# Transformer layer with windowed and pooled attention and top-2 mixture of experts

A Trainium2 kernel in raw Bass, and a series of changes to it. Each change is traced through the code, then its result is given.

The kernel runs one layer over two sequences of 1024 rows, with the tensor, scalar and vector engines each walking their own part of one shared `SCHEDULE` list under explicit semaphores. Attention runs as 8 units of 4 heads: the tensor engine fills three rotating score banks, the scalar engine applies `Exp` into a ring of five `prob` tiles, and the vector engine masks those tiles. The `out` matmuls then add windowed and pooled values into `bank[3 + u % 2]`, eight blocks of 64 columns per unit, and the `norm` step copies the sums and the softmax denominators out. Counting semaphores such as `score_full`, `exp_done`, `mask_done`, `out_done` and `norm_done` order the engines and guard the reuse of each buffer and bank. A gated expert stage with staged weight loads follows.

## The inputs

The reference program's inputs, by name, type and shape:

~~~text
L0_attn_x: float32 [2, 1024, 128]
L0_attn_W_attn: float32 [128, 384]
L0_attn_b_attn: float32 [384]
L0_attn_W_proj: float32 [128, 128]
L0_attn_b_proj: float32 [128]
L0_ffn_Wg: float32 [8, 128]
L0_ffn_W1: float32 [8, 512, 128]
L0_ffn_b1: float32 [8, 512]
L0_ffn_Wo: float32 [128, 256]
L0_ffn_bo: float32 [128]
~~~

## The kernel

This version passes the check below. Parts that the changes do not touch are left out, as marked.

~~~python
import concourse.bass as bass
from concourse import mybir
from contextlib import ExitStack
F32 = mybir.dt.float32
F32R = mybir.dt.float32r
U32 = mybir.dt.uint32
ALU = mybir.AluOpType
ACT = mybir.ActivationFunctionType
AX = mybir.AxisListType
P = 128
B, T, C = 2, 1024, 128
H, DH = 16, 8
WIN, POOLED, LEVELS = 64, 8, 4
NB = T // WIN
GH = 4
NG = H // GH
UNITS = B * NG
LK = LEVELS * POOLED
TT = T // P
SLOTS = 3
HR = GH * DH
VC = HR + GH
SR = SLOTS * HR
E, HID = 8, 256
TOPK = 2
LN_EPS, GATE_EPS = 1e-5, 1e-9
QSCALE = 1.0 / float(DH) ** 0.5
PAD = WIN
C_IDENT = 0
C_BAND = C_IDENT + P
C_POOLW = C_BAND + WIN
C_DEN = C_POOLW + 1
C_IOTA = C_DEN + GH
C_SPREAD = C_IOTA + E
C_HEAD = C_SPREAD + P
C_COLS = C_HEAD + GH
def shape_constants(np):
    c = np.zeros((P, C_COLS), np.float32)
    c[:, C_IDENT:C_IDENT + P] = np.eye(P)
    key, qry = np.arange(P)[:, None], np.arange(WIN)[None, :]
    c[:, C_BAND:C_BAND + WIN] = np.where((key > qry) & (key <= qry + WIN), np.finfo(np.float32).max, 0.0)
    weight = POOLED * 2.0 ** ((np.arange(P) % LK) // POOLED)
    c[:, C_POOLW] = weight
    for j in range(GH):
        c[j * LK:(j + 1) * LK, C_DEN + j] = weight[:LK]
    c[:, C_IOTA:C_IOTA + E] = np.arange(E)
    c[0:H, C_SPREAD:C_SPREAD + C] = np.arange(C)[None, :] // DH == np.arange(H)[:, None]
    for r in range(SR + 2 * GH):
        c[r, C_HEAD + r % GH] = 1.0
    return c
def weights_by_input(np, inputs):
    def paired(w, bias):
        rows = np.array(w, np.float32)
        rows[C - 1] = bias
        last = np.array(np.broadcast_to(w[C - 1], w.shape), np.float32)
        last[C - 1] = 0.0
        return rows, last
    def by_row(w):
        w = np.array(w, np.float32)
        for t in range(2):
            part = w[..., t * C:(t + 1) * C]
            part[...] = part.reshape(part.shape[:-1] + (NG, GH, DH)).swapaxes(-1, -2).reshape(part.shape).copy()
        return w
    wqkv, wqkv_last = paired(by_row(inputs["L0_attn_W_attn"]), by_row(inputs["L0_attn_b_attn"]))
    w1, w1_last = paired(np.asarray(inputs["L0_ffn_W1"]).transpose(2, 0, 1).reshape(C, E * 2 * HID), np.asarray(inputs["L0_ffn_b1"]).reshape(-1))
    wg, wg_last = paired(np.asarray(inputs["L0_ffn_Wg"]).T, 0.0)
    wo = np.asarray(inputs["L0_ffn_Wo"]).T.reshape(2, P, C).transpose(1, 0, 2)
# ... lines 68 to 72 left out
GENERAL = {"xT", "qk", "kp", "v", "pv", "guard", "shiftT", "spread", "proj", "x2T", "gatelog", "hidT", "y"}
ACT_LAST = {"v", "hidT"}
ACT_FIRST = {"xT", "qk", "kp", "x2T"}
LAG = 3
GUARD_AT = [2, 0, 0, 5, 3, 1, 0]
HEADS_AT = {(u, (5 if u == NG - 1 else 6) + j): [(u + 2, j)] for u in range(UNITS - 2) if u + 2 != NG for j in range(GH)}
HEADS_AT.update({(NG - 1, 0): [(NG, 0), (NG, 1)], (NG - 1, 1): [(NG, 2), (NG, 3)]})
HEADS_BY_DVE = [("heads", 0, 2), ("heads", 0, 3)]
SPU = 2 + NB // 2
def schedule():
# ... lines 83 to 87 left out
    def mask():
        s.append(("mask",) + unmasked.pop(0))
    def attend():
        u, k = local.pop(0)
        s.append(("out", u, k))
        if k % 4 == 1:
            s.extend(norms)
            norms.clear()
        if k % 4 == 3:
            norms.append(("values", u, k // 4))
        if k == NB // 2 - 1:
            norms.append(("norm", u))
# ... lines 100 to 149 left out
    for t in range(B * TT):
        for e in range(E):
            s.append(("hidden", t, e))
            s += beside.get((t, e), [])
            if t and e == 5:
                s.append(("hidT", t - 1))
            if t and e == 7:
                s.append(("y", t - 1))
    return s + [("hidT", B * TT - 1), ("y", B * TT - 1)]
SCHEDULE = schedule()
GEN = [s for s in SCHEDULE if s[0] in GENERAL]
GEN_AT = {s: n for n, s in enumerate(GEN)}
GEN_BANKS = 3
SCORE_BANKS = 3
HID_BANKS = 5
P_RING = 5
SIG_RING, TMP_RING = 3, 5
LAST_BY_PE = 2
LAST_EXPERTS = [(B * TT - 1, e) for e in range(E - LAST_BY_PE, E)]
STAGES = 3
LN_TILES = TT // 2
def build(nc, x_d, wqkv_d, wproj_d, bproj_d, wg_d, w1_d, wo_d, bo_d, const_d, out_d):
    ctx = ExitStack()
    with ctx:
        def sb(name, shape, dt=F32):
            return ctx.enter_context(nc.sbuf_tensor(name, shape, dt))
        def sem(name):
            return ctx.enter_context(nc.semaphore(name))
        const = sb("const", [P, C_COLS])
        ident = const[:, C_IDENT:C_IDENT + P]
        band = const[:, C_BAND:C_BAND + WIN]
        xres = sb("xres", [P, B * TT, C])
        xnorm = sb("xnorm", [P, B * TT, C])
# ... lines 183 to 223 left out
        w1_stage = [sb("w1_stage", [P, 2, 2 * HID]), sb("w1_stage2", [P, 2, 2 * HID]), xnorm[:, 0:TT, :].rearrange("p (n t) c -> p n (t c)", n=2)]
        w1T_hi = qmk[0][:, :, :].rearrange("p a (b n) -> p (a b) n", b=2)
        w1T_lo = arena[:, :, :].rearrange("p a (b n) -> p (a b) n", b=2)
        woT = sb("woT", [P, 2, C])
# ... lines 228 to 233 left out
        gidx = sb("gidx", [P, TT, 8], U32)
        gidx_f = sb("gidx_f", [P, TT, TOPK])
        gexp = sb("gexp", [P, TT, E])
        gsel = sb("gsel", [P, 2, TT, E])
        gsum = sb("gsum", [P, 4, TT])
        comb = sb("comb", [P, B * TT, E])
        csum = sb("csum", [P, B * TT])
        ring = [work[:, i * HID:(i + 1) * HID] for i in range(SIG_RING + TMP_RING + 4)]
        sig, gtmp = ring[0:SIG_RING], ring[SIG_RING:SIG_RING + TMP_RING]
        gacc = ring[SIG_RING + TMP_RING:SIG_RING + TMP_RING + 2]
        hidT = [r.rearrange("p (a q) -> p a q", a=2) for r in ring[SIG_RING + TMP_RING + 2:]]
        ybias = sb("ybias", [P, C])
        yout = [sb(f"yout{i}", [P, C]) for i in range(2)]
        bank = [ctx.enter_context(nc.psum_tensor(f"bank{i}", [P, 512], F32)) for i in range(8)]
        def gen_bank(step):
            return bank[5 + GEN_AT[step] % GEN_BANKS]
        x_in = [sem(f"x_in{b}") for b in range(3)]
        const_in, wqkv_in, late_in = sem("const_in"), sem("wqkv_in"), sem("late_in")
        w1_in = [sem(f"w1_in{i}") for i in range(STAGES)]
        mask_done = sem("mask_done")
        xt_ready = sem("xt_ready")
        den_in, rden_ready, rden_in = sem("den_in"), sem("rden_ready"), sem("rden_in")
        zero_ready = sem("zero_ready")
        ones_ready = sem("ones_ready")
        heads_ready = sem("heads_ready")
        wqkv_ready = sem("wqkv_ready")
        gen_full = sem("gen_full")
        gen_hi = sem("gen_hi")
        gen_dve = sem("gen_dve")
        gen_act = sem("gen_act")
        veps_ready, rstd_ready, nmr_ready = sem("veps_ready"), sem("rstd_ready"), sem("nmr_ready")
        xn_ready, ln2_ready = sem("xn_ready"), sem("ln2_ready")
        xb_ready = sem("xb_ready")
# ... lines 267 to 274 left out
        pks_in = sem("pks_in")
        score_full, exp_done, out_done, norm_done, vaug_ready = (sem(n) for n in ("score_full", "exp_done", "out_done", "norm_done", "vaug_ready"))
        w1_whole, w1_high, w1_ready = sem("w1_whole"), sem("w1_high"), sem("w1_ready")
        wg_ready = sem("wg_ready")
        gsub_ready, gexp_ready = sem("gsub_ready"), sem("gexp_ready")
        hid_full, sig_done, hid_done, acc_done = (sem(n) for n in ("hid_full", "sig_done", "hid_done", "acc_done"))
        out_sent = [sem(f"out_sent{i}") for i in range(2)]
        dve_step, pool_step = sem("dve_step"), sem("pool_step")
        def wait_gen_done(eng, step):
            kind = step[0] in ACT_LAST
            n = sum((s[0] in ACT_LAST) == kind for s in GEN[:GEN_AT[step] + 1])
            eng.wait_ge(gen_act if kind else gen_dve, n)
        def wait_gen_full(eng, step):
            eng.wait_ge(gen_full, GEN_AT[step] + 1)
        def wait_gen_hi(eng, step):
            eng.wait_ge(gen_hi, sum(s[0] in ACT_FIRST for s in GEN[:GEN_AT[step] + 1]))
        def wait_unit_loads(eng, u, *sems):
            for pair, n in sems:
                eng.wait_ge(pair[u % 2], 16 * n * (u // 2 + 1))
        def pv_part(eng, bk, ci, j):
            src = slice(ci * LK, (ci + 1) * LK)
            out = vpool[j * LK:(j + 1) * LK, ci:NB:4, :, j * DH:(j + 1) * DH]
            val = bk[src, :].rearrange("p (c g x) -> p c g x", c=4, g=NG)[:, :, :, j * DH:(j + 1) * DH]
            weight = const[src, C_POOLW:C_POOLW + 1]
            if ci >= 2:
                return eng.activation(out, val, ACT.Copy, scale=weight)
            return eng.tensor_scalar(out, val, weight, None, ALU.mult)
        def head_columns(eng, u, j):
            eng.wait_ge(pks_in, 48 * (u + 1))
            if u >= 2:
                eng.wait_ge(score_full, (u - 2) * SPU + 2)
            out = pkm[u % 2][0:SR, :, j, :]
            src = pks[:, :].bitcast(F32).rearrange("p (c k) -> p c k", k=LK)
            mine = const[0:SR, C_HEAD + j:C_HEAD + j + 1]
            if ("heads", u, j) in HEADS_BY_DVE:
                eng.tensor_scalar(out, src, mine, None, ALU.mult).then_inc(pkm_ready, 1)
            else:
                eng.activation(out, src, ACT.Copy, scale=mine).then_inc(pkm_ready, 1)
        PV_PARTS = [(ci, j) for ci in range(2) for j in range(GH)]
        QST, KST, QMK, SHIFT = (qst_in, 3), (kst_in, 3), (qmk_in, 4), (shift_in, 2)
        block = ctx.enter_context(nc.Block())
        @block.sync
        def _(sp):
            xv = x_d.rearrange("b (t p) c -> b p t c", p=P)
            sp.dma_start(xres[:, 0:TT // 2, :], xv[0, :, 0:TT // 2, :]).then_inc(x_in[0], 16)
            sp.dma_start(xres[:, TT // 2:TT, :], xv[0, :, TT // 2:TT, :]).then_inc(x_in[1], 16)
            sp.dma_start(const[:, :], const_d).then_inc(const_in, 16)
            sp.dma_start(xres[:, TT:2 * TT, :], xv[1]).then_inc(x_in[2], 16)
            sp.dma_start(wproj[:, :], wproj_d).then_inc(late_in, 16)
# ... lines 324 to 327 left out
            def move(dst, src):
                return sp.dma_start(dst.bitcast(F32), src.bitcast(F32))
            def load_w1(n):
                sp.dma_start(w1_stage[n % STAGES][:, :, :], w1_d[:, n]).then_inc(w1_in[n % STAGES], 16)
            def load_queries(u):
                b, g, s = u // NG, u % NG, u % 2
                rows = slice(g * HR, (g + 1) * HR)
                wait_gen_done(sp, ("qk", b, 0, 1))
                if u >= 2:
                    sp.wait_ge(score_full, (u - 2) * SPU + 2)
                    wait_unit_loads(sp, u - 2, QMK)
                for n, src in enumerate((q_hi, q_hi, q_lo)):
                    move(qst[s][n * HR:(n + 1) * HR, :], src[rows, :]).then_inc(qst_in[s], 16)
            def load_pooled(u):
                b, g, s = u // NG, u % NG, u % 2
                rows = slice(g * HR, (g + 1) * HR)
                if u:
                    sp.wait_ge(pkm_ready, GH * u)
                wait_gen_done(sp, ("kp", b))
                for n, src in enumerate((kpool_hi, kpool_lo, kpool_hi)):
                    move(pks[n * HR:(n + 1) * HR, :], src[rows, :]).then_inc(pks_in, 16)
            def load_stacks(u):
                load_queries(u)
                load_pooled(u)
            def load_keys(u):
                g, s = u % NG, u % 2
                rows = slice(g * HR, (g + 1) * HR)
                wait_gen_done(sp, ("qk", u // NG, 1, 1))
                if u >= 2:
                    sp.wait_ge(score_full, (u - 1) * SPU)
                for n, src in enumerate((k_hi, k_lo, k_hi)):
                    move(kst[s][n * HR:(n + 1) * HR, PAD:], src[rows, :]).then_inc(kst_in[s], 16)
            def load_head_queries(u):
                s = u % 2
                wait_unit_loads(sp, u, QST)
                if u < 2:
                    sp.wait_ge(zero_ready, 2 * u + 2)
                for j in range(GH):
                    move(qmk[s][j:SR:GH, j, :], qst[s][j:SR:GH, :]).then_inc(qmk_in[s], 16)
            def load_local(u):
                load_keys(u)
                load_head_queries(u)
            def load_shift(u):
                s = u % 2
                wait_gen_done(sp, ("shiftT", u))
                move(qmk[s][SR:SR + 2, :, :], nshiftT[:, :]).then_inc(shift_in[s], 16)
                move(qst[s][SR:SR + 2 * GH, :], nshiftT[:, :]).then_inc(shift_in[s], 16)
            def load_denominators(b):
                sp.wait_ge(norm_done, NG * (b + 1))
                for g in range(NG):
                    sp.dma_start(dcomp[g * HR:(g + 1) * HR, :], denom[g * HR:g * HR + GH, :]).then_inc(den_in, 16)
            def load_reciprocals(b):
                sp.wait_ge(rden_ready, b + 1)
                sp.dma_start(rden, dcomp[:, :]).then_inc(rden_in, 16)
# ... lines 382 to 420 left out
        def _(gp):
            steps = [0]
            def then(ins):
                steps[0] += 1
                ins.then_inc(pool_step, 1)
                gp.wait_ge(pool_step, steps[0])
            then(gp.memset(nhalf[:, :], -0.5))
            def rstd_of(n):
                cols = slice(LN_TILES * (n % 2), LN_TILES * (n % 2 + 1))
                gp.wait_ge(veps_ready, n + 1)
                gp.tensor_tensor(rstd[:, cols], veps[:, cols], nhalf[:, cols], ALU.pow).then_inc(rstd_ready, 1)
                if n >= 2 * B:
                    gp.wait_ge(rstd_ready, n + 1)
                    then(gp.tensor_tensor(nmr[:, cols], mv[:, cols, 0], rstd[:, cols], ALU.mult))
                    gp.tensor_scalar(nmr[:, cols], nmr[:, cols], -1.0, None, ALU.mult).then_inc(nmr_ready, 1)
            def add_bproj(b):
                gp.wait_ge(xn_ready, 2 * (b + 1))
                gp.wait_ge(late_in, 80)
                gp.tensor_tensor(xres[:, b * TT:(b + 1) * TT, :], xres[:, b * TT:(b + 1) * TT, :],
                                 bproj_b[:, :].unsqueeze(1).broadcast_to([P, TT, C]), ALU.add).then_inc(xb_ready, 1)
            def values_of(hu):
                u, h = hu // 2, hu % 2
                b, g = u // NG, u % NG
# ... lines 444 to 446 left out
                if hu >= 2:
                    gp.wait_ge(out_done, 4 * (hu - 1))
                half = NB // 2
                for j in range(GH):
# ... lines 451 to 453 left out
            def blank_keys(i):
                then(gp.memset(kst[i][:, 0:PAD].bitcast(F32), 0.0))
                gp.memset(kst[i][SR:SR + 2, :].bitcast(F32), 1.0).then_inc(zero_ready, 1)
                gp.wait_ge(zero_ready, 2 * i + 1)
            def blank_queries(i):
                gp.memset(qmk[i][:, :, :].bitcast(F32), 0.0).then_inc(zero_ready, 1)
                gp.wait_ge(zero_ready, 2 * i + 2)
            gp.memset(xnorm[:, :, C - 1:C], 1.0).then_inc(ones_ready, 1)
# ... lines 462 to 478 left out
            def whole_w1(n):
                st = w1_stage[n % STAGES]
                gp.wait_ge(w1_in[n % STAGES], 16 * (n // STAGES + 1))
                gp.tensor_tensor(st[:, 0, :], st[:, 0, :], st[:, 1, :], ALU.subtract).then_inc(w1_whole, 1)
# ... lines 483 to 506 left out
        def _(act):
# ... lines 508 to 514 left out
            for step in SCHEDULE:
# ... lines 516 to 536 left out
                elif kind == "v":
                    _, b, n = step
                    wait_gen_full(act, step)
                    if b:
                        act.wait_ge(vaug_ready, UNITS)
                    full = gen_bank(step)[:, :].rearrange("p (w c) -> p w c", w=4)
                    act.activation(vwin[:, 8 * n + 1:8 * n + 8:2, :], full, ACT.Copy)
                    act.activation(vwin[WIN:P, 8 * n:8 * n + 7:2, :], full[0:WIN], ACT.Copy)
                    k = 4 if n == 0 else 3
                    act.activation(vwin[0:WIN, 8 * n + 2:8 * n + 2 * k + 1:2, :], full[WIN:P, 0:k, :], ACT.Copy).then_inc(gen_act, 1)
                elif kind == "w1":
                    n = step[1]
# ... lines 549 to 572 left out
                elif kind == "score":
                    _, u, i = step
                    act.wait_ge(score_full, sc + 1)
                    if i < 2:
                        if u >= 2:
                            act.wait_ge(out_done, 8 * (u - 1))
                        act.activation(probp[u % 2][:, 8 * i:8 * (i + 1), :],
                                       bank[sc % SCORE_BANKS][:, :].rearrange("p (c q) -> p c q", q=WIN), ACT.Exp).then_inc(exp_done, 1)
                    else:
                        if lo >= P_RING:
                            act.wait_ge(out_done, lo - P_RING + 1)
                        act.activation(prob[lo % P_RING][:, :, :, :],
                                       bank[sc % SCORE_BANKS][:, :].rearrange("p (c j q) -> p c j q", c=2, j=GH), ACT.Exp).then_inc(exp_done, 1)
                        lo += 1
                    sc += 1
                elif kind == "norm":
# ... lines 589 to 594 left out
                    for e in range(2):
                        blocks = ob[:, :].rearrange("p (k q) -> p k q", q=WIN)
                        act.activation(by_parity[0][g * HR:(g + 1) * HR, :, e, :], blocks[64 * e:64 * e + HR], ACT.Copy)
                        ins = act.activation(by_parity[1][g * HR:g * HR + GH, :, e, :], blocks[64 * e + HR:64 * e + VC], ACT.Copy)
                    ins.then_inc(norm_done, 1)
                elif kind == "gate" and step[2] == 0:
                    act.wait_ge(gsub_ready, step[1] + 1)
                    act.activation(gexp[:, :, :], gexp[:, :, :], ACT.Exp).then_inc(gexp_ready, 1)
                elif kind == "hidden":
                    act.wait_ge(hid_full, hn + 1)
                    if hn == 0:
                        act.wait_ge(out_done, 8 * UNITS)
                    if hn >= SIG_RING:
                        act.wait_ge(hid_done, hn - SIG_RING + 1)
                    act.activation(sig[hn % SIG_RING][:, :], bank[hn % HID_BANKS][:, HID:2 * HID], ACT.Sigmoid).then_inc(sig_done, 1)
                    hn += 1
                elif kind == "hidT":
# ... lines 612 to 618 left out
        def _(dve):
            steps = [0]
            def then(ins):
                steps[0] += 1
                ins.then_inc(dve_step, 1)
                dve.wait_ge(dve_step, steps[0])
            def statistics(tiles):
                done = lns[0] - 1
                if done > 0:
                    dve.wait_ge(xn_ready, min(done, 2 * B))
                if done > 2 * B:
                    dve.wait_ge(ln2_ready, done - 2 * B)
                o = LN_TILES * (lns[0] % 2)
                for i, t in enumerate(tiles):
# ... lines 633 to 639 left out
            def normalise(tiles):
                o = LN_TILES * (lns[1] % 2)
                lns[1] += 1
                dve.wait_ge(rstd_ready, lns[1])
                for i, t in enumerate(tiles):
                    ins = dve.tensor_scalar(xnorm[:, t, 0:C - 1], xres[:, t, 0:C - 1], mv[:, o + i, 0:1], rstd[:, o + i:o + i + 1], ALU.subtract, ALU.mult)
                return ins
            def tiles_of(b, n):
                return range(b * TT + 4 * n, b * TT + 4 * n + 4)
            lns = [0, 0]
            def weights():
                dve.wait_ge(wqkv_in, 16)
                then(dve.tensor_tensor(wqkv[:, 0, :], wqkv[:, 0, :], wqkv[:, 1, :], ALU.subtract))
                then(dve.tensor_copy(wqkv_hi[:, :], wqkv[:, 0, :]))
                dve.tensor_tensor(wqkv_lo[:, :], wqkv[:, 0, :], wqkv_hi[:, :].bitcast(F32), ALU.subtract).then_inc(wqkv_ready, 1)
            def weight_columns():
                then(dve.tensor_copy(vpool[:, :, :, HR:VC].rearrange("p c g d -> p (c g) d"),
                                     const[:, C_DEN:C_DEN + GH].unsqueeze(1).broadcast_to([P, NB * NG, GH])))
            def gate(b, part):
                tiles = slice(b * TT, (b + 1) * TT)
                if part == 0:
                    wait_gen_done(dve, ("gatelog", b, 3))
                    for t in range(TT):
                        ins = dve.max(gtop[:, t, :], glog[:, t, :])
                    then(ins)
                    dve.tensor_tensor(gexp[:, :, :], glog[:, :, :], gtop[:, :, 0:1].broadcast_to([P, TT, E]), ALU.subtract).then_inc(gsub_ready, 1)
                if part == 1:
                    for t in range(TT):
                        ins = dve.max_index(gidx[:, t, :], gtop[:, t, :], glog[:, t, :])
                    then(ins)
                    then(dve.tensor_copy(gidx_f[:, :, :], gidx[:, :, 0:TOPK]))
                    for k in range(TOPK):
                        ins = dve.tensor_tensor(gsel[:, k, :, :], gidx_f[:, :, k:k + 1].broadcast_to([P, TT, E]),
                                                const[:, C_IOTA:C_IOTA + E].unsqueeze(1).broadcast_to([P, TT, E]), ALU.is_equal)
                    then(ins)
                if part == 2:
                    dve.wait_ge(gexp_ready, b + 1)
                    then(dve.tensor_reduce(gsum[:, 0, :], gexp[:, :, :], AX.X, ALU.add))
                    then(dve.reciprocal(gsum[:, 1, :], gsum[:, 0, :]))
                    dve.tensor_tensor(gexp[:, :, :], gexp[:, :, :], gsum[:, 1, :].unsqueeze(2).broadcast_to([P, TT, E]), ALU.mult)
                    then(dve.tensor_tensor(gsel[:, 0, :, :], gsel[:, 0, :, :], gsel[:, 1, :, :], ALU.add))
                    then(dve.tensor_tensor(gexp[:, :, :], gexp[:, :, :], gsel[:, 0, :, :], ALU.mult))
                if part == 3:
                    then(dve.tensor_reduce(gsum[:, 2, :], gexp[:, :, :], AX.X, ALU.add))
                    then(dve.tensor_scalar(gsum[:, 2, :], gsum[:, 2, :], GATE_EPS, None, ALU.add))
                    then(dve.reciprocal(gsum[:, 3, :], gsum[:, 2, :]))
                    then(dve.tensor_tensor(comb[:, tiles, :], gexp[:, :, :], gsum[:, 3, :].unsqueeze(2).broadcast_to([P, TT, E]), ALU.mult))
                    then(dve.tensor_reduce(csum[:, tiles], comb[:, tiles, :], AX.X, ALU.add))
            dve.memset(xT_hi[:, 0:PAD].bitcast(F32), 0.0)
            dve.memset(xT_lo[:, 0:PAD].bitcast(F32), 0.0)
            dve.memset(vpool[:, :, :, 0:HR].rearrange("p c g d -> p (c g) d"), 0.0)
            then(dve.memset(xpool[:, :, :, :], 0.0))
            hn = lo = 0
            for step in SCHEDULE:
                kind = step[0]
                if kind in GENERAL and kind not in ACT_LAST:
                    bk = gen_bank(step)
                    (wait_gen_hi if kind in ACT_FIRST else wait_gen_full)(dve, step)
                if kind == "weights":
                    weights()
                elif kind == "weight columns":
                    weight_columns()
                elif kind == "stat":
                    _, b, n = step
                    dve.wait_ge(x_in[n if b == 0 else 2], 16)
                    statistics(tiles_of(b, n))
                elif kind == "apply":
                    normalise(tiles_of(*step[1:])).then_inc(xn_ready, 1)
                elif kind == "xT":
                    _, b, n = step
                    if b:
# ... lines 711 to 715 left out
                elif kind == "pool":
                    wait_gen_done(dve, ("xT", step[1], 1))
                    for l in range(1, LEVELS):
                        pair = pool_sum[l - 1][:, :].rearrange("p (a two) -> p a two", two=2)
# ... lines 720 to 746 left out
                elif kind == "guard":
# ... lines 748 to 754 left out
                    mx = lmax[:, 2 * m:2 * m + 2, :, 0]
                    dve.tensor_reduce(mx[0:WIN, :, :], sc[0:WIN, :, 0, :, 0, :], AX.X, ALU.max)
                    dve.tensor_reduce(mx[WIN:P, :, :], sc[WIN:P, :, 1, :, 0, :], AX.X, ALU.max).then_inc(gen_dve, 1)
                elif kind == "shift":
                    u = step[1]
                    wait_gen_done(dve, ("guard", u, 3))
                    if u:
                        wait_gen_full(dve, ("shiftT", u - 1))
                    then(dve.tensor_reduce(nshift[:, :, :].rearrange("p j i -> p i j"), lmax[:, :, :, :], AX.X, ALU.min, negate=True))
                    then(dve.tensor_copy(nshift_parts[:, 0, :, :], nshift[:, :, :]))
                    dve.tensor_tensor(nshift_parts[:, 1, :, :], nshift[:, :, :], nshift_parts[:, 0, :, :].bitcast(F32), ALU.subtract)\
                       .then_inc(shift_ready, 1)
                elif kind == "shiftT":
                    u = step[1]
                    if u:
                        wait_unit_loads(dve, u - 1, SHIFT)
                    dve.tensor_copy(nshiftT[:, :], bk[0:2 * GH * TT, 0:P]).then_inc(gen_dve, 1)
                elif step in HEADS_BY_DVE:
                    head_columns(dve, *step[1:])
                elif kind == "mask":
                    _, u, k = step
                    dve.wait_ge(exp_done, u * SPU + 2 + k + 1)
                    dve.tensor_tensor(prob[lo % P_RING][:, :, :, :].rearrange("p c j q -> p (c j) q"),
                                      prob[lo % P_RING][:, :, :, :].rearrange("p c j q -> p (c j) q"),
                                      band.unsqueeze(1).broadcast_to([P, 2 * GH, WIN]), ALU.min).then_inc(mask_done, 1)
                    lo += 1
                elif kind == "rden":
                    dve.wait_ge(den_in, 16 * NG * (step[1] + 1))
                    dve.reciprocal(dcomp[:, :], dcomp[:, :]).then_inc(rden_ready, 1)
                elif kind == "spread":
                    _, b, h = step
                    cols = slice(512 * h, 512 * (h + 1))
                    dve.wait_ge(norm_done, NG * (b + 1))
                    dve.tensor_tensor(attT[:, cols], attT[:, cols], bk[:, :], ALU.mult).then_inc(gen_dve, 1)
                elif kind == "proj":
                    _, b, n = step
                    tiles = slice(b * TT + 4 * n, b * TT + 4 * n + 4)
# ... lines 792 to 798 left out
                elif kind == "w1":
                    n = step[1]
                    if n == 0:
                        wait_unit_loads(dve, UNITS - 1, QST, KST)
                        wait_unit_loads(dve, UNITS - 2, QST, KST)
                    dve.wait_ge(w1_high, n + 1)
                    dve.tensor_tensor(w1T_lo[:, n, :], w1_stage[n % STAGES][:, 0, :], w1T_hi[:, n, :].bitcast(F32), ALU.subtract).then_inc(w1_ready, 1)
# ... lines 806 to 819 left out
                elif kind == "hidden":
# ... lines 821 to 826 left out
                    else:
# ... lines 828 to 830 left out
                        dst = gtmp[m % TMP_RING]
                    dve.scalar_tensor_tensor(dst[:, :], bank[hn % HID_BANKS][:, 0:HID], comb[:, t, e:e + 1], sig[hn % SIG_RING][:, :],
                                             ALU.mult, ALU.mult).then_inc(hid_done, 1)
                    hn += 1
# ... lines 835 to 837 left out
                        dve.wait_ge(out_sent[t % 2], 16 * (t // 2))
                    if t:
                        wait_gen_done(dve, ("y", t - 1))
                    then(dve.scalar_tensor_tensor(ybias[:, :], bo_b[:, :], csum[:, t:t + 1], xres[:, t, :], ALU.mult, ALU.add))
                    dve.tensor_tensor(yout[t % 2][:, :], ybias[:, :], bk[:, 0:C], ALU.add).then_inc(gen_dve, 1)
        @block.tensor
        def _(pe):
            def split3(out, lhs, rhs, start=True, stop=True):
                pe.matmul(out, lhs[0], rhs[0], start=start, stop=False)
                pe.matmul(out, lhs[0], rhs[1], start=False, stop=False)
                return pe.matmul(out, lhs[1], rhs[0], start=False, stop=stop)
            wq, wk, wv = (tuple(w[:, t * C:(t + 1) * C] for w in (wqkv_hi, wqkv_lo)) for t in range(3))
            sc = lo = hn = 0
            for step in SCHEDULE:
                kind = step[0]
                if kind in GENERAL:
                    bk = gen_bank(step)
                    n = GEN_AT[step]
                    if n >= GEN_BANKS:
                        wait_gen_done(pe, GEN[n - GEN_BANKS])
                if kind == "xT":
                    _, b, n = step
                    pe.wait_ge(xn_ready, 2 * b + n + 1)
                    if b == n == 0:
                        pe.wait_ge(const_in, 16)
                        pe.wait_ge(ones_ready, 1)
                    for i in range(4):
                        ins = pe.transpose(bk[:, i * P:(i + 1) * P], xnorm[:, b * TT + 4 * n + i, :], ident)
                elif kind == "qk":
                    _, b, t, n = step
# ... lines 868 to 870 left out
                    ins = split3(bk[:, :], (wq, wk)[t], (xT_hi[:, cols], xT_lo[:, cols]))
                elif kind == "kp":
                    pe.wait_ge(pool_ready, step[1] + 1)
                    ins = split3(bk[:, :], wk, tuple(x[:, :, :].rearrange("p c k -> p (c k)") for x in (xpool_hi, xpool_lo)))
# ... lines 875 to 901 left out
                elif kind == "proj":
                    _, b, n = step
                    wait_gen_done(pe, ("spread", b, n))
                    pe.wait_ge(late_in, 80)
                    for i in range(4):
# ... lines 907 to 942 left out
                elif kind == "score":
                    _, u, i = step
                    s = u % 2
                    out = bank[sc % SCORE_BANKS]
                    if sc >= SCORE_BANKS:
                        pe.wait_ge(exp_done, sc - SCORE_BANKS + 1)
                    if i == 0:
                        pe.wait_ge(heads_ready, min(u, 1) + 1)
                        wait_unit_loads(pe, u, SHIFT)
                    if i < 2:
                        for k in range(8):
                            c = 8 * i + k
                            ins = pe.matmul(out[:, k * WIN:(k + 1) * WIN], pkm[s][0:SR + 2 * GH, c, :, :].rearrange("p j k -> p (j k)"),
                                            qst[s][0:SR + 2 * GH, c * WIN:(c + 1) * WIN], start=True, stop=True)
                    else:
                        if i == 2:
                            wait_unit_loads(pe, u, KST, QMK)
                        for k in range(2):
                            c = 2 * (i - 2) + k
                            ins = pe.matmul(out[:, k * 256:(k + 1) * 256], kst[s][0:SR + 2, c * WIN:c * WIN + P],
                                            qmk[s][0:SR + 2, :, c * WIN:(c + 1) * WIN], start=True, stop=True)
                    ins.then_inc(score_full, 1)
                    sc += 1
                elif kind == "out":
                    _, u, k = step
                    hu = 2 * u + k // 4
                    ob = bank[3 + u % 2]
                    pe.wait_ge(mask_done, lo + 1)
                    if k % 4 == 0:
                        pe.wait_ge(vaug_ready, hu + 1)
                    if k == 0 and u >= 2:
                        pe.wait_ge(norm_done, u - 1)
                    if k == 0 and u % NG == 0:
                        wait_gen_done(pe, ("pv", u // NG))
                    o = [ob[64 * e:64 * e + VC, k * WIN:(k + 1) * WIN] for e in range(2)]
                    for j in range(GH):
                        for e in range(2):
                            pe.matmul(o[e], vaug[hu % 2][:, (2 * k + e) % 8, j, :], prob[lo % P_RING][:, e, j, :], start=(j == 0), stop=False)
                    for e in range(2):
                        c = 2 * k + e
                        ins = pe.matmul(o[e], vpool[:, c, u % NG, :], probp[u % 2][:, c, :], start=False, stop=True)
                    ins.then_inc(out_done, 1)
                    lo += 1
                elif kind == "hidden":
                    _, t, e = step
                    b = t // TT
                    if hn >= HID_BANKS:
                        pe.wait_ge(hid_done, hn - HID_BANKS + 1)
                    elif hn == 0:
                        pe.wait_ge(exp_done, UNITS * SPU)
                    elif hn == SCORE_BANKS:
                        pe.wait_ge(norm_done, UNITS)
                    if hn == 0:
                        pe.wait_ge(w1_ready, E)
                    if e == 0 and t % TT == 0:
                        wait_gen_done(pe, ("x2T", b, 1))
                    rows = slice(PAD + (t % TT) * P, PAD + (t % TT + 1) * P)
                    ins = split3(bank[hn % HID_BANKS][:, :], tuple(x[:, rows] for x in x2T[b]), (w1T_hi[:, e, :], w1T_lo[:, e, :]))
                    ins.then_inc(hid_full, 1)
                    hn += 1
                if kind in GENERAL:
                    ins.then_inc(gen_full, 1)
def kernel(**inputs):
# ... lines 1006 to 1010 left out
    for name, a in weights_by_input(np, inputs).items():
        arrays[name] = np.ascontiguousarray(a)
        args.append(nc.dram_tensor(name, arrays[name].shape, mybir.dt.from_np(arrays[name].dtype), kind="ExternalInput").ap())
    args.append(nc.dram_tensor("out", (B, T, C), F32, kind="ExternalOutput").ap())
# ... lines 1015 to 1018 left out
~~~

## The check

Each version is built for the chip and then run in the instruction-level simulator with its race detector on. The run must end, and the outputs must be finite and agree with the reference within bounds. A version can fail by a data race (a PSUM bank conflict among them), a semaphore race, a deadlock, NaN or inf, wrong values, a read of memory that it has not written, or a refusal by the build. The simulator fills memory that was never written with NaN and refuses most reads of bytes that still belong to an earlier tile.

## Change 1, to the kernel above

This one passes the check and is taken as given; some later changes start from it.

~~~diff
--- before.py
+++ after.py
@@ -33,12 +33,14 @@
 C_IOTA = C_DEN + GH
 C_SPREAD = C_IOTA + E
 C_HEAD = C_SPREAD + P
-C_COLS = C_HEAD + GH
+C_BARRED = C_HEAD + GH
+C_COLS = C_BARRED + WIN
 def shape_constants(np):
     c = np.zeros((P, C_COLS), np.float32)
     c[:, C_IDENT:C_IDENT + P] = np.eye(P)
     key, qry = np.arange(P)[:, None], np.arange(WIN)[None, :]
     c[:, C_BAND:C_BAND + WIN] = np.where((key > qry) & (key <= qry + WIN), np.finfo(np.float32).max, 0.0)
+    c[:, C_BARRED:C_BARRED + WIN] = np.where((key > qry) & (key <= qry + WIN), 0.0, -2.0 ** 127)
     weight = POOLED * 2.0 ** ((np.arange(P) % LK) // POOLED)
     c[:, C_POOLW] = weight
     for j in range(GH):
@@ -167,6 +169,12 @@
 LAST_BY_PE = 2
 LAST_EXPERTS = [(B * TT - 1, e) for e in range(E - LAST_BY_PE, E)]
 STAGES = 3
+MASK_BY_PE = (1, 3, 5, 7)
+STILL = {("xT", 0, 0): 14, ("xT", 0, 1): 10, ("kp", 0): 8, ("guard", 0, 0): 10, ("shiftT", 0): 4, ("score", 0, 0): 6}
+STILL.update({("shiftT", u): 4 for u in range(1, UNITS)})
+STILL.update({("guard", u, 0): 2 for u in range(1, UNITS)})
+STILL.update({("score", u, 0): 2 for u in range(1, UNITS)})
+STILL.update({("spread", b, 0): 4 for b in range(B)})
 LN_TILES = TT // 2
 def build(nc, x_d, wqkv_d, wproj_d, bproj_d, wg_d, w1_d, wo_d, bo_d, const_d, out_d):
     ctx = ExitStack()
@@ -243,6 +251,9 @@
         gacc = ring[SIG_RING + TMP_RING:SIG_RING + TMP_RING + 2]
         hidT = [r.rearrange("p (a q) -> p a q", a=2) for r in ring[SIG_RING + TMP_RING + 2:]]
         ybias = sb("ybias", [P, C])
+        still = sb("still", [P, 512], F32R)
+        ident_r = sb("ident_r", [P, P], F32R)
+        bar = sb("bar", [P, WIN], F32R)[:, :]
         yout = [sb(f"yout{i}", [P, C]) for i in range(2)]
         bank = [ctx.enter_context(nc.psum_tensor(f"bank{i}", [P, 512], F32)) for i in range(8)]
         def gen_bank(step):
@@ -251,6 +262,7 @@
         const_in, wqkv_in, late_in = sem("const_in"), sem("wqkv_in"), sem("late_in")
         w1_in = [sem(f"w1_in{i}") for i in range(STAGES)]
         mask_done = sem("mask_done")
+        still_ready, bar_ready = sem("still_ready"), sem("bar_ready")
         xt_ready = sem("xt_ready")
         den_in, rden_ready, rden_in = sem("den_in"), sem("rden_ready"), sem("rden_in")
         zero_ready = sem("zero_ready")
@@ -284,6 +296,13 @@
             kind = step[0] in ACT_LAST
             n = sum((s[0] in ACT_LAST) == kind for s in GEN[:GEN_AT[step] + 1])
             eng.wait_ge(gen_act if kind else gen_dve, n)
+        def barred_by_pe(lo):
+            return lo % (NB // 2) in MASK_BY_PE
+        def wait_prob(eng, lo):
+            if barred_by_pe(lo):
+                eng.wait_ge(exp_done, lo // (NB // 2) * SPU + 2 + lo % (NB // 2) + 1)
+            else:
+                eng.wait_ge(mask_done, sum(not barred_by_pe(k) for k in range(lo + 1)))
         def wait_gen_full(eng, step):
             eng.wait_ge(gen_full, GEN_AT[step] + 1)
         def wait_gen_hi(eng, step):
~~~

## Change 2, on top of change 1

~~~diff
--- before.py
+++ after.py
@@ -174,7 +174,7 @@
 STILL.update({("shiftT", u): 4 for u in range(1, UNITS)})
 STILL.update({("guard", u, 0): 2 for u in range(1, UNITS)})
 STILL.update({("score", u, 0): 2 for u in range(1, UNITS)})
-STILL.update({("spread", b, 0): 4 for b in range(B)})
+STILL[("spread", 0, 0)] = 4
 LN_TILES = TT // 2
 def build(nc, x_d, wqkv_d, wproj_d, bproj_d, wg_d, w1_d, wo_d, bo_d, const_d, out_d):
     ctx = ExitStack()
@@ -672,6 +672,8 @@
                 then(dve.tensor_copy(wqkv_hi[:, :], wqkv[:, 0, :]))
                 dve.tensor_tensor(wqkv_lo[:, :], wqkv[:, 0, :], wqkv_hi[:, :].bitcast(F32), ALU.subtract).then_inc(wqkv_ready, 1)
             def weight_columns():
+                dve.tensor_copy(ident_r[:, :], ident)
+                dve.tensor_copy(bar, const[:, C_BARRED:C_BARRED + WIN]).then_inc(bar_ready, 1)
                 then(dve.tensor_copy(vpool[:, :, :, HR:VC].rearrange("p c g d -> p (c g) d"),
                                      const[:, C_DEN:C_DEN + GH].unsqueeze(1).broadcast_to([P, NB * NG, GH])))
             def gate(b, part):
@@ -704,6 +706,7 @@
                     then(dve.reciprocal(gsum[:, 3, :], gsum[:, 2, :]))
                     then(dve.tensor_tensor(comb[:, tiles, :], gexp[:, :, :], gsum[:, 3, :].unsqueeze(2).broadcast_to([P, TT, E]), ALU.mult))
                     then(dve.tensor_reduce(csum[:, tiles], comb[:, tiles, :], AX.X, ALU.add))
+            dve.memset(still[:, :].bitcast(F32), 0.0).then_inc(still_ready, 1)
             dve.memset(xT_hi[:, 0:PAD].bitcast(F32), 0.0)
             dve.memset(xT_lo[:, 0:PAD].bitcast(F32), 0.0)
             dve.memset(vpool[:, :, :, 0:HR].rearrange("p c g d -> p (c g) d"), 0.0)
@@ -792,10 +795,10 @@
                     head_columns(dve, *step[1:])
                 elif kind == "mask":
                     _, u, k = step
-                    dve.wait_ge(exp_done, u * SPU + 2 + k + 1)
-                    dve.tensor_tensor(prob[lo % P_RING][:, :, :, :].rearrange("p c j q -> p (c j) q"),
-                                      prob[lo % P_RING][:, :, :, :].rearrange("p c j q -> p (c j) q"),
-                                      band.unsqueeze(1).broadcast_to([P, 2 * GH, WIN]), ALU.min).then_inc(mask_done, 1)
+                    if not barred_by_pe(lo):
+                        dve.wait_ge(exp_done, u * SPU + 2 + k + 1)
+                        tile = prob[lo % P_RING][:, :, :, :].rearrange("p c j q -> p (c j) q")
+                        dve.tensor_tensor(tile, tile, band.unsqueeze(1).broadcast_to([P, 2 * GH, WIN]), ALU.min).then_inc(mask_done, 1)
                     lo += 1
                 elif kind == "rden":
                     dve.wait_ge(den_in, 16 * NG * (step[1] + 1))
@@ -866,9 +869,18 @@
                 pe.matmul(out, lhs[0], rhs[1], start=False, stop=False)
                 return pe.matmul(out, lhs[1], rhs[0], start=False, stop=stop)
             wq, wk, wv = (tuple(w[:, t * C:(t + 1) * C] for w in (wqkv_hi, wqkv_lo)) for t in range(3))
+            def keep_streaming(times, done):
+                u = done // (NB // 2)
+                if u >= 2:
+                    pe.wait_ge(norm_done, u - 1)
+                for _ in range(times):
+                    pe.matmul(bank[3 + u % 2][:, :], still[:, 0:P], still[:, :], start=(done % (NB // 2) == 0), stop=False, skip_group_check=True)
+            pe.wait_ge(still_ready, 1)
             sc = lo = hn = 0
             for step in SCHEDULE:
                 kind = step[0]
+                if step in STILL:
+                    keep_streaming(STILL[step], lo)
                 if kind in GENERAL:
                     bk = gen_bank(step)
                     n = GEN_AT[step]
@@ -976,17 +988,22 @@
                     else:
                         if i == 2:
                             wait_unit_loads(pe, u, KST, QMK)
+                        barred = barred_by_pe(i - 2)
+                        if barred:
+                            if u == 0:
+                                pe.wait_ge(bar_ready, 1)
+                            pe.matmul(out[:, :], ident_r[:, :], bar.unsqueeze(1).broadcast_to([P, 2 * GH, WIN]), start=True, stop=False)
                         for k in range(2):
                             c = 2 * (i - 2) + k
                             ins = pe.matmul(out[:, k * 256:(k + 1) * 256], kst[s][0:SR + 2, c * WIN:c * WIN + P],
-                                            qmk[s][0:SR + 2, :, c * WIN:(c + 1) * WIN], start=True, stop=True)
+                                            qmk[s][0:SR + 2, :, c * WIN:(c + 1) * WIN], start=not barred, stop=(k == 1 or not barred))
                     ins.then_inc(score_full, 1)
                     sc += 1
                 elif kind == "out":
                     _, u, k = step
                     hu = 2 * u + k // 4
                     ob = bank[3 + u % 2]
-                    pe.wait_ge(mask_done, lo + 1)
+                    wait_prob(pe, lo)
                     if k % 4 == 0:
                         pe.wait_ge(vaug_ready, hu + 1)
                     if k == 0 and u >= 2:
~~~

The change moves the masking of some score tiles into a matmul with `ident_r` and `bar`, and issues zero matmuls into the `out` banks before `STILL` steps. Two things are to be checked: whether finished columns of `bank[3 + u % 2]` survive a later `keep_streaming` matmul with `start=False`, and whether `wait_prob` counts exactly the `mask_done` increments that the vector engine still makes.

Each `out` step k writes 64 columns of its bank with `start=(j == 0)`. By the Trainium skill's PSUM page, that flag clears the written-bits, not the data, of the whole bank on the quadrants touched, and a later matmul without it overwrites where a bit is clear. After step k only block k has bits set. `keep_streaming` covers 128 partitions and 512 columns, with `start=False` whenever `done % 8` is not 0. Within a batch, `LAG = 3` leaves three tiles in the `local` queue when `("score", u + 1, 0)` comes, so `done % 8` is 5, as it is at `("shiftT", 4)` for unit 3. Block 4 gains zero, while finished blocks 0 to 3 are overwritten with zero.

`wait_prob` is right: the vector engine increments `mask_done` for even k only, the sum counts even tiles, and odd tiles wait for `exp_done` at 10u + k + 3.

The `norm` step then copies zero denominators from rows 32 to 35 and 96 to 99 of four blocks in eight. `load_denominators` brings them to `dcomp`, and `dve.reciprocal(dcomp[:, :], dcomp[:, :])` inverts zero in half of its elements.

Verdict: it produces NaN or inf.

Result: the version produced NaN or inf.

~~~text
NonfiniteError: dcomp has 8192 nonfinite elements, 50%
~~~

## Change 3, on top of change 1

~~~diff
--- before.py
+++ after.py
@@ -174,7 +174,7 @@
 STILL.update({("shiftT", u): 4 for u in range(1, UNITS)})
 STILL.update({("guard", u, 0): 2 for u in range(1, UNITS)})
 STILL.update({("score", u, 0): 2 for u in range(1, UNITS)})
-STILL.update({("spread", b, 0): 4 for b in range(B)})
+STILL[("spread", 0, 0)] = 4
 LN_TILES = TT // 2
 def build(nc, x_d, wqkv_d, wproj_d, bproj_d, wg_d, w1_d, wo_d, bo_d, const_d, out_d):
     ctx = ExitStack()
@@ -672,6 +672,8 @@
                 then(dve.tensor_copy(wqkv_hi[:, :], wqkv[:, 0, :]))
                 dve.tensor_tensor(wqkv_lo[:, :], wqkv[:, 0, :], wqkv_hi[:, :].bitcast(F32), ALU.subtract).then_inc(wqkv_ready, 1)
             def weight_columns():
+                dve.tensor_copy(ident_r[:, :], ident)
+                dve.tensor_copy(bar, const[:, C_BARRED:C_BARRED + WIN]).then_inc(bar_ready, 1)
                 then(dve.tensor_copy(vpool[:, :, :, HR:VC].rearrange("p c g d -> p (c g) d"),
                                      const[:, C_DEN:C_DEN + GH].unsqueeze(1).broadcast_to([P, NB * NG, GH])))
             def gate(b, part):
@@ -704,6 +706,7 @@
                     then(dve.reciprocal(gsum[:, 3, :], gsum[:, 2, :]))
                     then(dve.tensor_tensor(comb[:, tiles, :], gexp[:, :, :], gsum[:, 3, :].unsqueeze(2).broadcast_to([P, TT, E]), ALU.mult))
                     then(dve.tensor_reduce(csum[:, tiles], comb[:, tiles, :], AX.X, ALU.add))
+            dve.memset(still[:, :].bitcast(F32), 0.0).then_inc(still_ready, 1)
             dve.memset(xT_hi[:, 0:PAD].bitcast(F32), 0.0)
             dve.memset(xT_lo[:, 0:PAD].bitcast(F32), 0.0)
             dve.memset(vpool[:, :, :, 0:HR].rearrange("p c g d -> p (c g) d"), 0.0)
@@ -792,10 +795,10 @@
                     head_columns(dve, *step[1:])
                 elif kind == "mask":
                     _, u, k = step
-                    dve.wait_ge(exp_done, u * SPU + 2 + k + 1)
-                    dve.tensor_tensor(prob[lo % P_RING][:, :, :, :].rearrange("p c j q -> p (c j) q"),
-                                      prob[lo % P_RING][:, :, :, :].rearrange("p c j q -> p (c j) q"),
-                                      band.unsqueeze(1).broadcast_to([P, 2 * GH, WIN]), ALU.min).then_inc(mask_done, 1)
+                    if not barred_by_pe(lo):
+                        dve.wait_ge(exp_done, u * SPU + 2 + k + 1)
+                        tile = prob[lo % P_RING][:, :, :, :].rearrange("p c j q -> p (c j) q")
+                        dve.tensor_tensor(tile, tile, band.unsqueeze(1).broadcast_to([P, 2 * GH, WIN]), ALU.min).then_inc(mask_done, 1)
                     lo += 1
                 elif kind == "rden":
                     dve.wait_ge(den_in, 16 * NG * (step[1] + 1))
@@ -866,6 +869,13 @@
                 pe.matmul(out, lhs[0], rhs[1], start=False, stop=False)
                 return pe.matmul(out, lhs[1], rhs[0], start=False, stop=stop)
             wq, wk, wv = (tuple(w[:, t * C:(t + 1) * C] for w in (wqkv_hi, wqkv_lo)) for t in range(3))
+            def keep_streaming(times, done):
+                u = done // (NB // 2)
+                if u >= 2:
+                    pe.wait_ge(norm_done, u - 1)
+                for _ in range(times):
+                    pe.matmul(bank[3 + u % 2][:, :], still[:, 0:P], still[:, :], start=(done % (NB // 2) == 0), stop=False, skip_group_check=True)
+            pe.wait_ge(still_ready, 1)
             sc = lo = hn = 0
             for step in SCHEDULE:
                 kind = step[0]
@@ -976,30 +986,37 @@
                     else:
                         if i == 2:
                             wait_unit_loads(pe, u, KST, QMK)
+                        barred = barred_by_pe(i - 2)
+                        if barred:
+                            if u == 0:
+                                pe.wait_ge(bar_ready, 1)
+                            pe.matmul(out[:, :], ident_r[:, :], bar.unsqueeze(1).broadcast_to([P, 2 * GH, WIN]), start=True, stop=False)
                         for k in range(2):
                             c = 2 * (i - 2) + k
                             ins = pe.matmul(out[:, k * 256:(k + 1) * 256], kst[s][0:SR + 2, c * WIN:c * WIN + P],
-                                            qmk[s][0:SR + 2, :, c * WIN:(c + 1) * WIN], start=True, stop=True)
+                                            qmk[s][0:SR + 2, :, c * WIN:(c + 1) * WIN], start=not barred, stop=(k == 1 or not barred))
                     ins.then_inc(score_full, 1)
                     sc += 1
                 elif kind == "out":
                     _, u, k = step
                     hu = 2 * u + k // 4
                     ob = bank[3 + u % 2]
-                    pe.wait_ge(mask_done, lo + 1)
+                    wait_prob(pe, lo)
                     if k % 4 == 0:
                         pe.wait_ge(vaug_ready, hu + 1)
-                    if k == 0 and u >= 2:
-                        pe.wait_ge(norm_done, u - 1)
+                    if k == 0:
+                        keep_streaming(1, lo)
                     if k == 0 and u % NG == 0:
                         wait_gen_done(pe, ("pv", u // NG))
                     o = [ob[64 * e:64 * e + VC, k * WIN:(k + 1) * WIN] for e in range(2)]
                     for j in range(GH):
                         for e in range(2):
-                            pe.matmul(o[e], vaug[hu % 2][:, (2 * k + e) % 8, j, :], prob[lo % P_RING][:, e, j, :], start=(j == 0), stop=False)
+                            pe.matmul(o[e], vaug[hu % 2][:, (2 * k + e) % 8, j, :], prob[lo % P_RING][:, e, j, :], start=False, stop=False,
+                                      skip_group_check=True)
                     for e in range(2):
                         c = 2 * k + e
-                        ins = pe.matmul(o[e], vpool[:, c, u % NG, :], probp[u % 2][:, c, :], start=False, stop=True)
+                        ins = pe.matmul(o[e], vpool[:, c, u % NG, :], probp[u % 2][:, c, :], start=False, stop=True,
+                                        skip_group_check=True)
                     ins.then_inc(out_done, 1)
                     lo += 1
                 elif kind == "hidden":
~~~

The change masks some score tiles with a matmul of `ident_r` and `bar`, and opens each unit's `out` bank with one `keep_streaming` zero matmul, after which all `out` matmuls accumulate. Two things are to be checked: whether each barred tile's `start` flags add both score halves onto the `bar` values, and whether `keep_streaming(1, lo)` clears the whole bank only after its previous unit was read.

A barred tile begins with `ident_r` times `bar`, `start=True`, over all 128 partitions and 512 columns of its score bank. That writes `bar` and sets every written-bit. The two halves, k = 0 and 1, then cover 256 columns each with `start=False`, so both add. The bank was free by `exp_done`. `bar_ready` follows the copies of `ident_r` and `bar` on the vector queue, a strict FIFO. `wait_prob` takes `exp_done` for odd k and counts even tiles for `mask_done`, the only ones the vector engine still masks: 4 per unit.

`keep_streaming(1, lo)` runs at `k == 0`, where `lo` is 8u, so `start` is true and the bank is `bank[3 + u % 2]`. Unit u-2 used that bank last. For `u >= 2` the call waits for `norm_done` u-1, which counts units 0 to u-2 and is raised by the last read of each `norm`.

The call zeroes 512 columns in all four quadrants. By the Trainium skill's PSUM page, matmuls without the flag then add where bits are set, so the unit's `out` matmuls add up from zero.

Verdict: it passes the check.

Result: the version passed the check.

## Change 4, on top of change 3

~~~diff
--- before.py
+++ after.py
@@ -870,7 +870,7 @@
                 return pe.matmul(out, lhs[1], rhs[0], start=False, stop=stop)
             wq, wk, wv = (tuple(w[:, t * C:(t + 1) * C] for w in (wqkv_hi, wqkv_lo)) for t in range(3))
             def keep_streaming(times, done):
-                u = done // (NB // 2)
+                u = min(done // (NB // 2), UNITS - 1)
                 if u >= 2:
                     pe.wait_ge(norm_done, u - 1)
                 for _ in range(times):
@@ -879,6 +879,8 @@
             sc = lo = hn = 0
             for step in SCHEDULE:
                 kind = step[0]
+                if step in STILL:
+                    keep_streaming(STILL[step], lo)
                 if kind in GENERAL:
                     bk = gen_bank(step)
                     n = GEN_AT[step]
~~~

The change calls `keep_streaming` before every step listed in `STILL` and clamps its unit index to `UNITS - 1`. Two things are to be checked: whether no call with `start=True` reaches a bank whose sums the `norm` step has yet to read, including where the clamp applies, and whether the `norm_done` wait at each `STILL` step can be met without later tensor-engine work.

`lo` rises once per `out`, so `done % 8` is 0 only when no unit is part-way through its outs. At `done` = 8u the call writes `bank[3 + u % 2]`, last used by unit u-2, after `norm_done` u-1 has counted units 0 to u-2 as read. Inside unit u the call has `start=False`; the `k == 0` call set every written-bit of that bank, so `still` adds 0.0. The clamp acts only at `done` = 64. The xT and kp entries are batch 0's and precede every out; guard, shiftT and score entries precede their own unit's outs, so `done` is at most 56. The one spread entry is batch 0's: `attT` and the `norm` rows `g * HR` carry no batch index, so it precedes unit 4's `norm`, for which `out` (6, 0) waits. The clamp never acts.

Inside a unit, the `k == 0` call has already met the same wait. At `done` = 8u it needs `("norm", u - 2)`. `attend` places that after `("out", u - 1, 1)`, ahead of the six outs already issued since. Nothing later on the tensor engine stands before it in `SCHEDULE`.

Verdict: it passes the check.

Result: the version passed the check.

## Change 5, on top of change 3

~~~diff
--- before.py
+++ after.py
@@ -879,6 +879,8 @@
             sc = lo = hn = 0
             for step in SCHEDULE:
                 kind = step[0]
+                if step in STILL:
+                    keep_streaming(STILL[step], lo)
                 if kind in GENERAL:
                     bk = gen_bank(step)
                     n = GEN_AT[step]
@@ -1004,8 +1006,8 @@
                     wait_prob(pe, lo)
                     if k % 4 == 0:
                         pe.wait_ge(vaug_ready, hu + 1)
-                    if k == 0:
-                        keep_streaming(1, lo)
+                    if k == 0 and u >= 2:
+                        pe.wait_ge(norm_done, u - 1)
                     if k == 0 and u % NG == 0:
                         wait_gen_done(pe, ("pv", u // NG))
                     o = [ob[64 * e:64 * e + VC, k * WIN:(k + 1) * WIN] for e in range(2)]
~~~

The change calls `keep_streaming` before each `STILL` step and replaces the call at `k == 0` of `out` with the plain `norm_done` wait, leaving the `out` matmuls at `start=False`. Two things are to be checked: whether every unit's bank gets a `start=True` matmul before its first `out` matmul, and whether `keep_streaming` calls inside a unit leave that unit's partial sums unchanged.

Every `out` matmul has `start=False`, so until the `hidden` steps the only clearing matmul on banks 3 and 4 is `keep_streaming` at `done % 8 == 0`. Unit u therefore needs a `STILL` step at exactly `lo` = 8u. Unit 7 needs one at 56. Its own entries end with `("score", 7, 0)`, which waits for the shift loads that follow shiftT and guard. `LAG = 3` leaves three tiles of unit 6 queued there, so `lo` is 53: `start=False`, into bank 3. `("spread", 0, 0)` precedes unit 4's `norm`, which refills the batch-less rows, and so precedes `out` (6, 0). No entry follows. Unit 7's bank 4 gets no clear.

Calls inside a unit add zeros from `still` where the written-bits are set, so they leave partial sums unchanged.

The `norm_done` wait at `k == 0` orders the read of unit 5 but erases nothing. By the Trainium skill's PSUM page, matmuls without the flag add where bits are set. Unit 7's numerators and denominators therefore include what unit 5 left, and batch 1 comes out finite but wrong.

Verdict: it gives wrong values.

Result: the version gave wrong values.

~~~text
output 0 (2, 1024, 128): relative error 4.015e-01 (under 2e-2 is asked for); farthest at (1, 368, 21): 3.1889615058898926 for -1.1213951110839844
~~~
